# A change to a kernel

A Trainium2 kernel in Tile. Each change is traced through the code before it is run; then its result is given, and at the end why.

## The inputs

The reference program's inputs, by name, type and shape:

~~~text
x: float32 [16, 256, 128]
ctx_1024: float32 [16, 64, 128]
fside_BxSxS2_0: float32 [16, 256, 64]
mask_BxS2_ik0: int32 [16, 64]
mask_1x1xSxS2_ik0: int32 [1, 1, 256, 64]
mask_SxS2_bk1: bool [256, 64]
mask_BxS2_bf0: bool [16, 64]
g_xattn: float32 [4]
g_ffn: float32 [4]
L0_xattn_Wq_w: float32 [128, 128]
L0_xattn_Wq_b: float32 [128]
L0_xattn_Wk_w: float32 [128, 128]
L0_xattn_Wk_b: float32 [128]
L0_xattn_Wv_w: float32 [128, 128]
L0_xattn_Wv_b: float32 [128]
L0_xattn_Wo_w: float32 [128, 128]
L0_xattn_Wo_b: float32 [128]
L0_ffn_gate_w: float32 [8, 128]
L0_ffn_W1: float32 [8, 128, 512]
L0_ffn_b1: float32 [8, 512]
L0_ffn_W2: float32 [8, 512, 128]
L0_ffn_b2: float32 [8, 128]
L0_ffn_sW1: float32 [128, 512]
L0_ffn_sb1: float32 [512]
L0_ffn_sW2: float32 [512, 128]
L0_ffn_sb2: float32 [128]
L1_xattn_w_q: float32 [128, 128]
L1_xattn_b_q: float32 [128]
L1_xattn_w_k: float32 [128, 128]
L1_xattn_b_k: float32 [128]
L1_xattn_w_v: float32 [128, 128]
L1_xattn_b_v: float32 [128]
L1_xattn_w_o: float32 [128, 128]
L1_xattn_b_o: float32 [128]
L1_ffn_weight: float32 [128, 128]
L2_xattn_Wq: float32 [128, 128]
L2_xattn_bq: float32 [128]
L2_xattn_Wk: float32 [128, 128]
L2_xattn_bk: float32 [128]
L2_xattn_Wv: float32 [128, 128]
L2_xattn_bv: float32 [128]
L2_xattn_Wo: float32 [128, 128]
L2_xattn_bo: float32 [128]
L2_ffn_w_gate: float32 [128, 16]
L2_ffn_w_noise: float32 [128, 16]
L2_ffn_W1: float32 [16, 128, 256]
L2_ffn_b1: float32 [16, 256]
L2_ffn_W2: float32 [16, 256, 128]
L2_ffn_b2: float32 [16, 128]
L3_xattn_Wq: float32 [128, 128]
L3_xattn_bq: float32 [128]
L3_xattn_Wk: float32 [128, 128]
L3_xattn_bk: float32 [128]
L3_xattn_Wv: float32 [128, 128]
L3_xattn_bv: float32 [128]
L3_xattn_Wo: float32 [128, 128]
L3_xattn_bo: float32 [128]
L3_ffn_switch_w: float32 [128, 8]
L3_ffn_switch_b: float32 [8]
L3_ffn_w1: float32 [8, 128, 512]
L3_ffn_b1: float32 [8, 512]
L3_ffn_w2: float32 [8, 512, 128]
L3_ffn_b2: float32 [8, 128]
~~~

## The kernel

This version passes the check below.

~~~python
from contextlib import ExitStack
import concourse.bass as bass
import concourse.tile as tile
from concourse import mybir
from concourse._compat import with_exitstack
from concourse.masks import make_identity
F32 = mybir.dt.float32
BF16 = mybir.dt.bfloat16
I32 = mybir.dt.int32
U8 = mybir.dt.uint8
AF = mybir.ActivationFunctionType
ALU = mybir.AluOpType
AX = mybir.AxisListType
P = 128
B, S, D = 16, 256, 128
S2 = 64
H, DK = 16, 8
E, F, NF = 8, 512, 4
F2, NF2 = 256, 2
NBLK = 8
SCALE = float(1.0 / 8.0**0.5)
LN_EPS = 1e-5
NEG = -1.0e9
HUGE = 1.5e38
C_BQ, C_BK, C_SB1, C_B12 = 0, 4, 8, 12
NCOL = 14
R_BV, R_BO, R_B2L2, R_SB2, R_SWB, R_G = 0, 512, 1024, 1152, 1280, 1288
NROW = 1296
PK_W2, PK_B1, PK_B2 = F, 2 * F, 2 * F + NF
NPK = 2 * F + NF + D
NT = B * S // P
def sorted_tiles(k):
    n = k * NT + E - 1
    return n + n % 2
@with_exitstack
def flamingo_kernel(
    ctx: ExitStack,
    tc: tile.TileContext,
    x: bass.AP,
    ctxT: bass.AP,
    fsideT: bass.AP,
    mask1: bass.AP,
    mask1T: bass.AP,
    mask2: bass.AP,
    mask2T: bass.AP,
    mask3T: bass.AP,
    kpm3T: bass.AP,
    attn_w: bass.AP,
    cols: bass.AP,
    rows: bass.AP,
    gate_wT: bass.AP,
    pk_l0: bass.AP,
    sw1: bass.AP,
    sw2: bass.AP,
    tern_wT: bass.AP,
    w1_l2: bass.AP,
    w2_l2: bass.AP,
    switch_w: bass.AP,
    pk_l3: bass.AP,
    out: bass.AP,
):
    nc = tc.nc
    const = ctx.enter_context(tc.tile_pool(name="const", bufs=1))
    work = ctx.enter_context(tc.tile_pool(name="work", bufs=2))
    psum = ctx.enter_context(tc.tile_pool(name="psum", bufs=2, space=bass.MemoryType.PSUM))
    dram = ctx.enter_context(tc.tile_pool(name="dram", bufs=1, space=bass.MemoryType.DRAM))
    def cst(shape, name, dtype=F32, tag=None):
        return const.tile(shape, dtype, tag=tag or name, name=name)
    def wrk(shape, tag, bufs=2, dtype=F32):
        return work.tile(shape, dtype, tag=tag, name=tag, bufs=bufs)
    def ps_bank(dtype=F32):
        return psum.tile([P, 2048 // mybir.dt.size(dtype)], dtype, tag="bank", name="bank", bufs=8)
    xs = [cst([P, 2, D], f"x{b}") for b in range(B)]
    rows_sb = cst([P, NROW], "rows_sb")
    cols_sb = cst([P, NCOL], "cols_sb")
    ctx2 = cst([P, B, 2, S2], "ctx2")
    wa = cst([P, 16, P], "wa")
    nc.sync.dma_start(ctx2[:, :, 0, :], ctxT)
    nc.scalar.dma_start(wa[:, 0:4, :], attn_w[:, 0:4, :])
    nc.scalar.dma_start(rows_sb, rows.partition_broadcast(P))
    nc.scalar.dma_start(cols_sb, cols)
    def load_x(b):
        nc.sync.dma_start(xs[b], x[b].rearrange("(t p) d -> p t d", p=P))
    for b in range(4):
        load_x(b)
    gw0 = cst([P, E], "gw0")
    nc.scalar.dma_start(gw0, gate_wT)
    sw1_sb = cst([P, F], "sw1_sb")
    nc.scalar.dma_start(sw1_sb, sw1)
    sw2_sb = cst([P, NF, D], "sw2_sb")
    nc.scalar.dma_start(sw2_sb, sw2.rearrange("(c p) d -> p c d", p=P))
    for b in range(4, B):
        load_x(b)
    m2i = cst([P, 2, S2], "m2i", I32)
    nc.sync.dma_start(m2i, mask2.rearrange("(t p) k -> p t k", p=P))
    def load_by_key(dst, src):
        v = src.rearrange("(h k) n -> k h n", h=2)
        for g in range(4):
            nc.sync.dma_start(dst[32 * g : 32 * g + 32], v)
    m1c = cst([P, 2, B], "m1c", I32)
    load_by_key(m1c, mask1T)
    k3c = cst([P, 2, B], "k3c", U8)
    load_by_key(k3c, kpm3T)
    nc.sync.dma_start(wa[:, 4:16, :], attn_w[:, 4:16, :])
    twT = cst([P, P], "twT")
    nc.sync.dma_start(twT, tern_wT)
    w1_2 = cst([P, F2], "w1_2")
    nc.sync.dma_start(w1_2, w1_l2)
    w2_2 = cst([P, NF2, D], "w2_2")
    nc.sync.dma_start(w2_2, w2_l2.rearrange("(c p) d -> p c d", p=P))
    gw3 = cst([P, E], "gw3")
    nc.sync.dma_start(gw3, switch_w)
    zeros = cst([P, D], "zeros")
    nc.gpsimd.memset(zeros, 0.0)
    srt = {}
    for l, k in ((0, 2), (3, 1)):
        n = sorted_tiles(k)
        xd = dram.tile([n * P, D], F32, name=f"xsort{l}", tag=f"xsort{l}")
        yd = dram.tile([n * P, D], F32, name=f"ysort{l}", tag=f"ysort{l}")
        nc.scalar.dma_start(
            xd.rearrange("(n p) d -> p n d", p=P), zeros.unsqueeze(1).to_broadcast([P, n, D])
        )
        srt[l] = (k, n, xd, yd)
    ident = cst([P, P], "ident")
    make_identity(nc, ident)
    hmask = cst([P, H], "hmask")
    nc.gpsimd.memset(hmask, 1.0)
    nc.gpsimd.affine_select(
        out=hmask, in_=hmask, compare_op=ALU.is_ge, fill=0.0,
        base=0, pattern=[[-DK, H]], channel_multiplier=1,
    )
    nc.gpsimd.affine_select(
        out=hmask, in_=hmask, compare_op=ALU.is_ge, fill=0.0,
        base=DK - 1, pattern=[[DK, H]], channel_multiplier=-1,
    )
    mhalf = cst([P, 2], "mhalf")
    nc.gpsimd.memset(mhalf, -0.5)
    falling = cst([P, E], "falling")
    for e in range(E):
        nc.gpsimd.memset(falling[:, e : e + 1], float(E - e))
    ones = cst([P, P], "ones")
    nc.gpsimd.memset(ones, 1.0)
    before = cst([P, P], "before")
    nc.gpsimd.affine_select(
        out=before, in_=ones, compare_op=ALU.is_gt, fill=0.0,
        base=0, pattern=[[1, P]], channel_multiplier=-1,
    )
    carry = cst([P, E, NT], "carry")
    nc.gpsimd.memset(carry, 1.0)
    nc.gpsimd.memset(carry[:, :, 0:1], 0.0)
    nmax = sorted_tiles(2)
    starts = cst([1, nmax], "starts")
    nc.gpsimd.iota(
        starts, pattern=[[P, nmax]], base=0, channel_multiplier=0,
        allow_small_or_imprecise_dtypes=True,
    )
    vx0s = []
    for i in range(2):
        v = cst([P, 4, 4, 32], f"vx0_{i}")
        nc.gpsimd.memset(v, 0.0)
        vx0s.append(v)
    vxs = []
    for i in range(2):
        v = cst([P, 4, H // 2, 32], f"vx{i}")
        nc.gpsimd.memset(v, 0.0)
        for hl in range(2):
            nc.gpsimd.memset(v[64 * hl : 64 * hl + 64, :, :, 16 + hl : 17 + hl], 1.0)
        vxs.append(v)
    hmask4 = cst([P, 4], "hmask4")
    nc.vector.tensor_reduce(hmask4, hmask.rearrange("p (g j) -> p j g", j=4), AX.X, ALU.max)
    id32 = cst([P, 32], "id32")
    nc.vector.tensor_reduce(id32, ident.rearrange("p (g k) -> p k g", k=32), AX.X, ALU.max)
    ksel = cst([P, 2, 2, 2, 32], "ksel")
    nc.gpsimd.memset(ksel, 0.0)
    for h in range(2):
        nc.vector.tensor_copy(
            ksel[:, h, :, h, :], id32.unsqueeze(1).to_broadcast([P, 2, 32])
        )
    id32b = cst([P, 32], "id32b", BF16)
    nc.vector.tensor_copy(id32b, id32)
    kselb = cst([P, 2, 2, 2, 32], "kselb", BF16)
    nc.vector.tensor_copy(kselb, ksel)
    sel4 = cst([P, 4], "sel4")
    nc.vector.tensor_reduce(
        sel4, id32[:, 0:12].rearrange("p (c j) -> p j c", j=4), AX.X, ALU.max
    )
    msel = cst([P, 4, S2], "msel", BF16)
    nc.vector.tensor_scalar(
        msel, sel4.unsqueeze(2).to_broadcast([P, 4, S2]), -1.0, None, ALU.mult
    )
    identb = cst([P, P], "identb", BF16)
    nc.vector.tensor_copy(identb, ident)
    mx3s = []
    for i in range(3):
        m = cst([P, 2, 4, 32], f"mx3_{i}", BF16)
        nc.gpsimd.memset(m, 0.0)
        mx3s.append(m)
    nc.vector.tensor_copy(ctx2[:, :, 1, :], ctx2[:, :, 0, :])
    tg = cst([P, 8], "tg")
    nc.scalar.activation(tg, rows_sb[:, R_G : R_G + 8], AF.Tanh)
    def early_late(name):
        return cst([P, NBLK * 512], name, tag="early_late")
    xnT_all = early_late("xnT_all").rearrange("p (k n) -> p k n", n=512)
    fill1s = []
    def tg_attn(l):
        return tg[:, l : l + 1]
    def tg_ffn(l):
        return tg[:, 4 + l : 5 + l]
    def wq(l):
        return wa[:, 4 * l, :]
    def wk(l):
        return wa[:, 4 * l + 1, :]
    def wv(l):
        return wa[:, 4 * l + 2, :]
    def wo(l):
        return wa[:, 4 * l + 3, :]
    bks = cst([P, 4], "bks")
    nc.vector.tensor_scalar(bks, cols_sb[:, C_BK : C_BK + 4], SCALE, None, ALU.mult)
    tgbo = cst([P, 4, D], "tgbo")
    def scale_wo(l):
        nc.gpsimd.tensor_scalar(wo(l), wo(l), tg_attn(l), None, ALU.mult)
        nc.gpsimd.tensor_scalar(
            tgbo[:, l, :], rows_sb[:, R_BO + l * D : R_BO + (l + 1) * D], tg_attn(l), None, ALU.mult
        )
    def layernorm(xb, xn):
        st = wrk([P, 2, 6], "ln_st", 3)
        mv = wrk([P, 2, 2], "ln_mv", 3)
        ve = wrk([P, 2], "ln_ve", 3)
        rs = wrk([P, 2], "ln_rs", 3)
        for j in range(2):
            nc.vector.bn_stats(st[:, j, :], xb[:, j, :])
            nc.vector.bn_aggr(mv[:, j, :], st[:, j, :])
        nc.gpsimd.tensor_scalar(ve, mv[:, :, 1], LN_EPS, None, ALU.add)
        nc.gpsimd.tensor_tensor(rs, ve, mhalf, ALU.pow)
        for j in range(2):
            nc.vector.tensor_scalar(
                xn[:, j, :], xb[:, j, :], mv[:, j, 0:1], rs[:, j : j + 1], ALU.subtract, ALU.mult
            )
    def add_to_x(b, ps):
        nc.vector.tensor_tensor(xs[b], xs[b], ps, ALU.add)
    kv = {}
    def k_prep(l):
        kt = wrk([P, B, S2], "kt", 2)
        for i in range(2):
            ps = ps_bank()
            nc.tensor.matmul(
                ps.rearrange("p (b k) -> p b k", k=S2),
                wk(l),
                ctx2[:, 8 * i : 8 * i + 8, 0, :],
                start=True,
                stop=True,
            )
            nc.scalar.activation(
                kt[:, 8 * i : 8 * i + 8, :].rearrange("p b k -> p (b k)"),
                ps, AF.Identity, bias=bks[:, l : l + 1], scale=SCALE,
            )
        if l == 1:
            nc.gpsimd.tensor_tensor(kt, kt, late["keep1"], ALU.mult)
        kv[l] = kt
    def bv(l):
        return rows_sb[:, R_BV + l * D : R_BV + (l + 1) * D]
    def v_prep0(pair):
        pv = ps_bank()
        for i in range(2):
            nc.tensor.matmul(
                pv[half(i), 0:P], ctx2[:, 2 * pair + i, 0, :], wv(0), start=True, stop=True
            )
        blocks = vx0s[pair % 2].rearrange("p g j (e d) -> p g (j e) d", d=DK)
        nc.vector.tensor_tensor(
            blocks[:, :, 0::5, :],
            pv[:, 0:P].rearrange("p (g j d) -> p g j d", j=4, d=DK),
            bv(0).rearrange("p (g j d) -> p g j d", j=4, d=DK),
            ALU.add,
        )
    def v_prep(l, q):
        pv = ps_bank().rearrange("p (j n) -> p j n", n=P)
        for j in range(4):
            nc.tensor.matmul(
                pv[:, j, :],
                ctx2[:, 4 * q + j].rearrange("p r k -> p (r k)"),
                wv(l),
                start=True,
                stop=True,
            )
        for hl in range(2):
            rng = slice(64 * hl, 64 * hl + 64)
            nc.vector.tensor_tensor(
                vxs[q % 2][rng, :, :, hl * DK : (hl + 1) * DK],
                pv.rearrange("p j (c h d) -> p j c h d", h=2, d=DK)[rng, :, :, hl, :],
                bv(l).rearrange("p (c h d) -> p c h d", h=2, d=DK)[rng, :, hl, :]
                .unsqueeze(1)
                .to_broadcast([64, 4, H // 2, DK]),
                ALU.add,
            )
    def attn_prep(l, b):
        kexp = wrk([P, 4, S2], "kexp4", 5)
        nc.gpsimd.tensor_tensor(
            kexp,
            kv[l][:, b, :].unsqueeze(1).to_broadcast([P, 4, S2]),
            hmask4.unsqueeze(2).to_broadcast([P, 4, S2]),
            ALU.mult,
        )
        xn = wrk([P, 2, D], "xn")
        layernorm(xs[b], xn)
        nc.gpsimd.tensor_tensor(
            xs[b], xs[b], tgbo[:, l, :].unsqueeze(1).to_broadcast([P, 2, D]), ALU.add
        )
        pt = ps_bank()
        for j in range(2):
            nc.tensor.transpose(pt[:, j * P : (j + 1) * P], xn[:, j, :], ident)
        xnT = wrk([P, 2 * P], "xnT_a")
        nc.scalar.copy(xnT, pt[:, 0 : 2 * P])
        pq = ps_bank()
        nc.tensor.matmul(pq[:, 0 : 2 * P], wq(l), xnT, start=True, stop=True)
        qT = wrk([P, 2 * P], "qT", 5)
        bq = cols_sb[:, C_BQ + l : C_BQ + l + 1]
        if l == 2:
            nc.vector.scalar_tensor_tensor(
                qT, pq[:, 0 : 2 * P], bq, late["some2"], ALU.add, ALU.mult
            )
        else:
            nc.scalar.activation(qT, pq[:, 0 : 2 * P], AF.Identity, bias=bq)
        fill = None
        if l == 1:
            fill = fill1s[b % 5]
            load_by_key(fill, fsideT[b])
            for h in range(2):
                nc.gpsimd.tensor_scalar(
                    fill[:, h, :], fill[:, h, :],
                    late["keep1c"][:, h, b : b + 1], late["pad1c"][:, h, b : b + 1],
                    ALU.mult, ALU.add,
                )
        elif l == 2:
            fill = late["fill2c"]
        elif l == 3:
            fill = wrk([P, 2, S], "fill3x", 5, BF16)
            for h in range(2):
                nc.gpsimd.tensor_scalar(
                    fill[:, h, :], late["fill3c"][:, h, :],
                    late["fill3b"][:, h, b : b + 1], None, ALU.min,
                )
        return qT, kexp, fill
    def strip(g):
        return slice(32 * g, 32 * g + 32)
    def half(j):
        return slice(64 * j, 64 * j + 64)
    def scores0(t, preps):
        sc = [ps_bank().rearrange("p (j q) -> p j q", q=P) for _ in range(4)]
        for j in range(4):
            for g in range(4):
                for i, (qT, kexp, _) in enumerate(preps):
                    nc.tensor.matmul(
                        sc[g][half(i), j, :],
                        kexp[strip(g), j, :],
                        qT[strip(g), t * P : (t + 1) * P],
                        start=True, stop=True,
                    )
        m4 = wrk([P, 4, P], "ov", 2)
        for g in range(4):
            nc.vector.tensor_reduce(
                m4[:, g, :], sc[g].rearrange("p j q -> p q j"), AX.X, ALU.max
            )
        nc.vector.tensor_tensor(m4[:, 0:2, :], m4[:, 0:2, :], m4[:, 2:4, :], ALU.max)
        nc.vector.tensor_tensor(m4[:, 0, :], m4[:, 0, :], m4[:, 1, :], ALU.max)
        ss = [wrk([P, NPK + 1], "wb", 6)[:, 0 : 8 * P] for _ in range(2)]
        for g in range(4):
            nc.vector.tensor_tensor(
                ss[g // 2].rearrange("p (g j q) -> p g j q", g=2, q=P)[:, g % 2],
                sc[g],
                m4[:, 0, :].unsqueeze(1).to_broadcast([P, 4, P]),
                ALU.subtract,
            )
        for s in ss:
            nc.scalar.activation(s, s, AF.Exp)
        return ss
    def divide0(ss):
        sm = wrk([P, 8 * P], "big", 4)
        nc.gpsimd.tensor_tensor(sm, ss[0], ss[1], ALU.add)
        n = 4 * P
        while n >= P:
            nc.vector.tensor_tensor(sm[:, 0:n], sm[:, 0:n], sm[:, n : 2 * n], ALU.add)
            n //= 2
        rc = wrk([P, P], "rc0")
        nc.vector.reciprocal(rc, sm[:, 0:P])
        for s in ss:
            s3 = s.rearrange("p (h q) -> p h q", q=P)
            nc.gpsimd.tensor_tensor(
                s3, s3, rc.unsqueeze(1).to_broadcast([P, 8, P]), ALU.mult
            )
    def values0(pair, t, ss, oTs):
        po = [ps_bank() for _ in range(2)]
        for j in range(4):
            for g in range(4):
                s4 = ss[g // 2].rearrange("p (g j q) -> p g j q", g=2, q=P)
                for i in range(2):
                    nc.tensor.matmul(
                        po[i][strip(g), 0:P],
                        vx0s[pair % 2][half(i), g, j, :],
                        s4[half(i), g % 2, j, :],
                        start=(j == 0), stop=(j == 3),
                    )
        for i in range(2):
            nc.scalar.copy(oTs[i][:, t * P : (t + 1) * P], po[i][:, 0:P])
    def attention0():
        n = B
        preps, at, oTs = {}, {}, {}
        for b in range(2):
            preps[b] = attn_prep(0, b)
        for u in range(n + 2):
            if u < n:
                at[u] = scores0(u % 2, [preps[u // 2 * 2 + i] for i in range(2)])
            if 0 <= u - 1 < n:
                divide0(at[u - 1])
            if u < n and u + 2 < n:
                preps[u + 2] = attn_prep(0, u + 2)
            v = u - 2
            if 0 <= v < n:
                pair, t = v // 2, v % 2
                if t == 0:
                    v_prep0(pair)
                    oTs[pair] = [wrk([P, S], "oTx", 4) for _ in range(2)]
                values0(pair, t, at.pop(v), oTs[pair])
                if t == 1:
                    for i in range(2):
                        project(0, 2 * pair + i, oTs[pair][i])
    def max_scores(l, b, prep):
        qT, kexp, fill = prep
        sc = [ps_bank() for _ in range(4)]
        i32 = id32 if l == 1 else id32b
        for t in range(2):
            ts = slice(t * P, (t + 1) * P)
            def out(g):
                return sc[g][:, t * 256 : (t + 1) * 256]
            for g in range(4):
                nc.tensor.matmul(
                    out(g), qT[strip(g), ts], kexp[strip(g)].rearrange("p h k -> p (h k)"),
                    start=True, stop=False,
                )
            for h in range(2):
                for g in range(4):
                    nc.tensor.matmul(
                        out(g).rearrange("p (h k) -> p h k", k=S2)[:, :, 32 * h : 32 * h + 32],
                        fill[strip(g), h, ts],
                        i32[strip(g)].unsqueeze(1).to_broadcast([32, 4, 32]),
                        start=False, stop=(h == 1),
                    )
        mx = wrk([P, 2, 4, 4], "mx", 3)
        for g in range(4):
            nc.vector.tensor_reduce(
                mx[:, :, g, :], sc[g].rearrange("p (t h k) -> p t h k", h=4, k=S2), AX.X, ALU.max
            )
        if l == 3:
            nc.vector.tensor_scalar(mx, mx, -HUGE / 1.5, None, ALU.max)
        m3 = mx3s[b % 3]
        for i in range(3):
            part = m3[:, :, :, 4 * i : 4 * i + 4]
            nc.gpsimd.tensor_copy(part, mx)
            if i < 2:
                nc.gpsimd.tensor_tensor(mx, mx, part, ALU.subtract)
        return m3
    def turn_max(m3):
        pm = ps_bank(BF16)
        for t in range(2):
            nc.tensor.transpose(
                pm[:, t * P : (t + 1) * P], m3[:, t].rearrange("p g c -> p (g c)"), identb
            )
        mT = wrk([P, S], "mT3", 2, BF16)
        nc.vector.tensor_copy(mT, pm[:, 0:S])
        return mT
    def exp_scores(l, b, prep, mT):
        qT, kexp, fill = prep
        sc = [ps_bank() for _ in range(4)]
        ks = ksel if l == 1 else kselb
        for i in range(2):
            def out(g):
                return sc[g][:, i * S : (i + 1) * S]
            for g in range(4):
                nc.tensor.matmul(
                    out(g),
                    kexp[strip(g), 2 * i : 2 * i + 2, :].rearrange("p h k -> p (h k)"),
                    qT[strip(g)],
                    start=True, stop=False,
                )
            for h in range(2):
                for g in range(4):
                    nc.tensor.matmul(
                        out(g),
                        ks[strip(g), h].rearrange("p h e k -> p (h e k)"),
                        fill[strip(g), h, :],
                        start=False, stop=False,
                    )
            for g in range(4):
                nc.tensor.matmul(
                    out(g),
                    msel[strip(g), 2 * i : 2 * i + 2, :].rearrange("p h k -> p (h k)"),
                    mT[strip(g)],
                    start=False, stop=True,
                )
        pTs = [wrk([P, NPK + 1], "wb", 6)[:, 0 : 4 * S] for _ in range(2)]
        for g in range(4):
            nc.scalar.activation(
                pTs[g // 2][:, (g % 2) * 512 : (g % 2 + 1) * 512], sc[g], AF.Exp
            )
        return pTs
    def values(b, pTs):
        po = ps_bank().rearrange("p (i q) -> p i q", q=S)
        for i in range(2):
            for g in range(4):
                c = 2 * g + i
                nc.tensor.matmul(
                    po[strip(g), i, :],
                    vxs[b // 4 % 2][:, b % 4, c, :],
                    pTs[c // 4][:, (c % 4) * S : (c % 4 + 1) * S],
                    start=True, stop=True,
                )
        ov = wrk([P, 2, S], "ov", 2)
        nc.scalar.copy(ov, po)
        return ov
    def divide(ov):
        pt = ps_bank().rearrange("p (t g i c) -> p t g i c", t=2, g=4, c=32)
        for t in range(2):
            for i in range(2):
                nc.tensor.transpose(pt[:, t, :, i, :], ov[:, i, t * P : (t + 1) * P], ident)
        pt = pt.rearrange("p t g i c -> p (t g i) c")
        rc = wrk([P, 16, 2], "rc")
        nc.vector.reciprocal(rc, pt[:, :, 16:18])
        o = wrk([P, 2, D], "o")
        nc.vector.tensor_tensor(
            o.rearrange("p t (c h d) -> p (t c) h d", h=2, d=DK),
            pt[:, :, 0:16].rearrange("p c (h d) -> p c h d", d=DK),
            rc.unsqueeze(3).to_broadcast([P, 16, 2, DK]),
            ALU.mult,
        )
        return o
    def turn_out(o):
        pt = ps_bank()
        for t in range(2):
            nc.tensor.transpose(pt[:, t * P : (t + 1) * P], o[:, t, :], ident)
        oT = wrk([P, S], "oTx", 4)
        nc.scalar.copy(oT, pt[:, 0:S])
        return oT
    def project(l, b, oT):
        py = ps_bank()
        for t in range(2):
            nc.tensor.matmul(
                py[:, t * D : (t + 1) * D], oT[:, t * P : (t + 1) * P], wo(l),
                start=True, stop=True,
            )
        add_to_x(b, py[:, 0 : 2 * D].rearrange("p (t d) -> p t d", d=D))
    def attention(l):
        preps, m3, at, ov, oo, oT = {}, {}, {}, {}, {}, {}
        mT = {}
        for i in range(-3, B + 3):
            if 0 <= i < B:
                at[i] = exp_scores(l, i, preps.pop(i), mT.pop(i))
            if 0 <= i + 2 < B:
                m3[i + 2] = max_scores(l, i + 2, preps[i + 2])
            if i % 4 == 3 and i // 4 + 1 < 4:
                v_prep(l, i // 4 + 1)
            if 0 <= i - 1 < B:
                ov[i - 1] = values(i - 1, at.pop(i - 1))
            if 0 <= i + 1 < B:
                mT[i + 1] = turn_max(m3.pop(i + 1))
            if 0 <= i - 2 < B:
                oT[i - 2] = turn_out(oo.pop(i - 2))
            if 0 <= i + 3 < B:
                preps[i + 3] = attn_prep(l, i + 3)
            if 0 <= i - 1 < B:
                oo[i - 1] = divide(ov.pop(i - 1))
            if 0 <= i - 2 < B:
                project(l, i - 2, oT.pop(i - 2))
    def ffn_norm(blk, keep=0):
        pt = ps_bank()
        for i in range(2):
            if keep:
                xn = xn_all[:, 4 * blk + 2 * i : 4 * blk + 2 * i + 2, :]
            else:
                xn = wrk([P, 2, D], "xn")
            layernorm(xs[2 * blk + i], xn)
            for j in range(2):
                k = 2 * i + j
                nc.tensor.transpose(pt[:, k * P : (k + 1) * P], xn[:, j, :], ident)
        xnT = xnT_all[:, blk, :] if keep == 2 else wrk([P, 512], "xnT_f")
        nc.scalar.copy(xnT, pt)
        return xnT
    def bc8(a):
        return a.unsqueeze(2).to_broadcast([P, 4, E])
    oh_all = [cst([P, E, NT], f"oh_all{i}") for i in range(2)]
    gate = [cst([P, NT], f"gate{i}") for i in range(2)]
    place = [cst([P, NT], f"place{i}", I32) for i in range(2)]
    expert = cst([1, sorted_tiles(2)], "expert", I32)
    xn_all = cst([P, NT, D], "xn_all")
    def router(l, blk, xnT):
        pl = ps_bank()
        for t in range(4):
            nc.tensor.matmul(
                pl[:, t * E : (t + 1) * E],
                xnT[:, t * P : (t + 1) * P],
                gw0 if l == 0 else gw3,
                start=True,
                stop=True,
            )
        pl3 = pl[:, 0 : 4 * E].rearrange("p (t e) -> p t e", e=E)
        pr = wrk([P, 4, E], "r_p")
        if l == 0:
            nc.vector.tensor_copy(pr, pl3)
        else:
            swb = rows_sb[:, R_SWB : R_SWB + E]
            nc.vector.tensor_tensor(pr, pl3, swb.unsqueeze(1).to_broadcast([P, 4, E]), ALU.add)
        mx = wrk([P, 4], "r_mx")
        nc.vector.tensor_reduce(mx, pr, AX.X, ALU.max)
        nc.vector.tensor_tensor(pr, pr, bc8(mx), ALU.subtract)
        nc.scalar.activation(pr, pr, AF.Exp)
        sm = wrk([P, 4], "r_sm")
        nc.vector.tensor_reduce(sm, pr, AX.X, ALU.add)
        rc = wrk([P, 4], "r_rc")
        nc.vector.reciprocal(rc, sm)
        nc.vector.tensor_tensor(pr, pr, bc8(rc), ALU.mult)
        def first_largest(p, n):
            m = wrk([P, 4], f"r_m{n}")
            nc.vector.tensor_reduce(m, p, AX.X, ALU.max)
            oh = wrk([P, 4, E], f"r_oh{n}")
            nc.vector.tensor_tensor(oh, p, bc8(m), ALU.is_equal)
            nc.vector.scalar_tensor_tensor(
                oh, oh, 2.0 * E, falling.unsqueeze(1).to_broadcast([P, 4, E]), ALU.mult, ALU.add
            )
            c = wrk([P, 4], f"r_c{n}")
            nc.vector.tensor_reduce(c, oh, AX.X, ALU.max)
            nc.vector.tensor_tensor(oh, oh, bc8(c), ALU.is_equal)
            return m, oh
        t4 = slice(4 * blk, 4 * blk + 4)
        def keep(k, oh, m):
            nc.vector.tensor_copy(oh_all[k][:, :, t4], oh.rearrange("p t e -> p e t"))
            nc.vector.tensor_tensor(
                gate[k][:, t4], m, tg_ffn(l).to_broadcast([P, 4]), ALU.mult
            )
        m1, oh1 = first_largest(pr, 1)
        if l == 3:
            keep(0, oh1, m1)
            return
        p2 = wrk([P, 4, E], "r_p2")
        nc.vector.scalar_tensor_tensor(p2, oh1, -2.0, pr, ALU.mult, ALU.add)
        m2, oh2 = first_largest(p2, 2)
        den = wrk([P, 4], "r_den")
        nc.vector.tensor_tensor(den, m1, m2, ALU.add)
        nc.vector.reciprocal(den, den)
        for m in (m1, m2):
            nc.vector.tensor_tensor(m, m, den, ALU.mult)
        keep(0, oh1, m1)
        keep(1, oh2, m2)
    def places(l):
        k, n, _, _ = srt[l]
        cnt = oh_all[0]
        if k == 2:
            cnt = wrk([P, E, NT], "rt_cnt", 1)
            nc.vector.tensor_tensor(cnt, oh_all[0], oh_all[1], ALU.add)
        flat = "p e t -> p (e t)"
        pr, pt = ps_bank(), ps_bank()
        W = E * NT
        nc.tensor.matmul(pt[:, 0:W], ones, cnt.rearrange(flat), start=True, stop=True)
        nc.tensor.matmul(pr[:, 0:W], before, cnt.rearrange(flat), start=True, stop=True)
        tot = wrk([P, E, NT], "rt_tot", 1)
        nc.vector.tensor_copy(tot.rearrange(flat), pt[:, 0:W])
        upto = wrk([P, E, NT], "rt_upto", 1)
        nc.vector.tensor_tensor_scan(
            upto.rearrange(flat), carry.rearrange(flat), tot.rearrange(flat), 0.0,
            ALU.mult, ALU.add,
        )
        padi = wrk([P, E], "rt_padi", 1, I32)
        nc.vector.tensor_scalar(padi, upto[:, :, NT - 1], float(P - 1), None, ALU.add)
        nc.vector.tensor_scalar(padi, padi, -P, None, ALU.bitwise_and)
        pad = wrk([P, E], "rt_pad", 1)
        nc.vector.tensor_copy(pad, padi)
        ends = wrk([P, E], "rt_ends", 1)
        nc.vector.tensor_tensor_scan(ends, ones[:, 0:E], pad, 0.0, ALU.mult, ALU.add)
        nc.vector.tensor_tensor(pad, ends, pad, ALU.subtract)
        nc.vector.tensor_tensor(upto, upto, tot, ALU.subtract)
        nc.vector.tensor_tensor(
            upto, upto, pad.unsqueeze(2).to_broadcast([P, E, NT]), ALU.add
        )
        nc.vector.tensor_tensor(
            upto.rearrange(flat), upto.rearrange(flat), pr[:, 0:W], ALU.add
        )
        pos = []
        for i in range(k):
            mine = wrk([P, E, NT], "rt_mine", 1)
            nc.vector.tensor_tensor(mine, upto, oh_all[i], ALU.mult)
            at = wrk([P, NT], "rt_at", 1)
            nc.vector.tensor_reduce(at, mine.rearrange("p e t -> p t e"), AX.X, ALU.add)
            nc.vector.tensor_copy(place[i], at)
            pos.append(place[i])
        past = wrk([1, nmax, E], "rt_past", 1)
        nc.vector.tensor_tensor(
            past[:, 0:n, :],
            starts[:, 0:n].unsqueeze(2).to_broadcast([1, n, E]),
            ends[0:1, :].unsqueeze(1).to_broadcast([1, n, E]),
            ALU.is_ge,
        )
        ex = wrk([1, nmax], "rt_ex", 1)
        nc.vector.tensor_reduce(ex[:, 0:n], past[:, 0:n, :], AX.X, ALU.add)
        nc.vector.tensor_scalar(expert[:, 0:n], ex[:, 0:n], float(E - 1), None, ALU.min)
        return pos
    def up(xnT, w1, b1_col, func):
        halves = []
        for i in range(2):
            h = wrk([P, 2, 512], "big", 4)
            for j in range(2):
                c = 2 * i + j
                ph = ps_bank()
                nc.tensor.matmul(
                    ph, w1[:, c * P : (c + 1) * P], xnT, start=True, stop=True
                )
                nc.scalar.activation(
                    h[:, j, :], ph, func, bias=cols_sb[:, b1_col + c : b1_col + c + 1]
                )
            halves.append(h)
        return halves
    def down(halves, w2):
        py = ps_bank().rearrange("p (t d) -> p t d", d=D)
        for t in range(4):
            for c in range(NF):
                nc.tensor.matmul(
                    py[:, t, :],
                    halves[c // 2][:, c % 2, t * P : (t + 1) * P],
                    w2[:, c, :],
                    start=(c == 0),
                    stop=(c == NF - 1),
                )
        return py
    def shared_expert(xnTs):
        sb2 = wrk([P, D], "s_b2", 1)
        nc.gpsimd.tensor_scalar(sb2, rows_sb[:, R_SB2 : R_SB2 + D], tg_ffn(0), None, ALU.mult)
        hs = up(xnTs[0], sw1_sb, C_SB1, AF.Gelu)
        for blk in range(NBLK):
            nxt = up(xnTs[blk + 1], sw1_sb, C_SB1, AF.Gelu) if blk + 1 < NBLK else None
            for b in (2 * blk, 2 * blk + 1):
                nc.gpsimd.tensor_tensor(
                    xs[b], xs[b], sb2.unsqueeze(1).to_broadcast([P, 2, D]), ALU.add
                )
            py = down(hs, sw2_sb)
            for i in range(2):
                add_to_x(2 * blk + i, py[:, 2 * i : 2 * i + 2, :])
            hs = nxt
    def moe(l, pk, func, mid):
        k, n, xd, yd = srt[l]
        xnTs = []
        for blk in range(NBLK):
            xnT = ffn_norm(blk, keep=k)
            router(l, blk, xnT)
            if l == 0:
                xnTs.append(xnT)
        pos = places(l)
        for t in range(NT):
            for i in range(k):
                ins = nc.gpsimd.indirect_dma_start(
                    out=xd,
                    out_offset=bass.IndirectOffsetOnAxis(ap=pos[i][:, t : t + 1], axis=0),
                    in_=xn_all[:, t, :],
                    in_offset=None,
                )
                tc.declare_no_dep(ins.ins, group=f"sc{l}", reason="rows are unique")
                tc.add_to_no_dep_group(f"sc{l}", ins.ins)
        if l == 0:
            shared_expert(xnTs)
            make_masks()
        def fetch(q):
            wb = [wrk([P, NPK + 1], "wb", 6) for _ in range(2)]
            for i in range(2):
                now = wb[i][0:1, NPK:].bitcast(I32)
                nc.gpsimd.tensor_copy(now, expert[0:1, 2 * q + i : 2 * q + i + 1])
                e = nc.sync.value_load(now, min_val=0, max_val=E - 1)
                nc.sync.dma_start(
                    wb[i][:, 0:NPK], pk[bass.ds(e, 1)].rearrange("o p c -> (o p) c")
                )
            xg = wrk([P, 2, D], "fill3x", 5)
            nc.sync.dma_start(
                xg, xd[2 * q * P : (2 * q + 2) * P, :].rearrange("(t p) d -> p t d", p=P)
            )
            return wb, xg
        def turn(xg):
            pt = ps_bank()
            for i in range(2):
                nc.tensor.transpose(pt[:, i * P : (i + 1) * P], xg[:, i, :], ident)
            xgT = wrk([P, 2 * P], "xnT_a")
            nc.vector.tensor_copy(xgT, pt[:, 0 : 2 * P])
            return xgT
        def widen(wb, xgT):
            h = wrk([P, 2, 512], "big", 4)
            for i in range(2):
                ph = ps_bank()
                for c in range(NF):
                    cs = slice(c * P, (c + 1) * P)
                    nc.tensor.matmul(
                        ph[:, cs], wb[i][:, cs], xgT[:, i * P : (i + 1) * P],
                        start=True, stop=True,
                    )
                for c in range(NF):
                    cs = slice(c * P, (c + 1) * P)
                    nc.scalar.activation(
                        h[:, i, cs], ph[:, cs], func,
                        bias=wb[i][:, PK_B1 + c : PK_B1 + c + 1],
                    )
            return h
        def narrow(q, wb, h):
            py = ps_bank().rearrange("p (t d) -> p t d", d=D)
            for i in range(2):
                for c in range(NF):
                    nc.tensor.matmul(
                        py[:, i, :],
                        h[:, i, c * P : (c + 1) * P],
                        wb[i][:, PK_W2 + c * D : PK_W2 + (c + 1) * D],
                        start=(c == 0),
                        stop=(c == NF - 1),
                    )
            y = wrk([P, 2, D], "ov", 2)
            for i in range(2):
                nc.vector.tensor_tensor(
                    y[:, i, :], py[:, i, :], wb[i][:, PK_B2 : PK_B2 + D], ALU.add
                )
            nc.sync.dma_start(
                yd[2 * q * P : (2 * q + 2) * P, :].rearrange("(t p) d -> p t d", p=P), y
            )
        nq = n // 2
        got = {q: fetch(q) for q in range(2)}
        xt = {0: turn(got[0][1])}
        hh = {}
        for q in range(nq + 1):
            if q + 2 < nq:
                got[q + 2] = fetch(q + 2)
            if q + 1 < nq:
                xt[q + 1] = turn(got[q + 1][1])
            if q < nq:
                hh[q] = widen(got[q][0], xt.pop(q))
            if q >= 1:
                narrow(q - 1, got.pop(q - 1)[0], hh.pop(q - 1))
        if mid is not None:
            mid()
        for t in range(NT):
            for i in range(k):
                yg = wrk([P, D], "yg", 4)
                nc.gpsimd.indirect_dma_start(
                    out=yg,
                    out_offset=None,
                    in_=yd,
                    in_offset=bass.IndirectOffsetOnAxis(ap=pos[i][:, t : t + 1], axis=0),
                )
                xt_ = xs[t // 2][:, t % 2, :]
                nc.vector.scalar_tensor_tensor(
                    xt_, yg, gate[i][:, t : t + 1], xt_, ALU.mult, ALU.add
                )
            if l == 3 and t % 2 == 1:
                b = t // 2
                nc.sync.dma_start(out[b].rearrange("(t p) d -> p t d", p=P), xs[b])
    def ffn_ternary(mid):
        ra = wrk([P, 1], "t_ra")
        nc.vector.tensor_reduce(ra, twT, AX.X, ALU.add, apply_absolute_value=True)
        pa = ps_bank()
        nc.tensor.matmul(pa[:, 0:1], ones, ra, start=True, stop=True)
        sc = wrk([P, 1], "t_sc")
        nc.vector.tensor_scalar(sc, pa[:, 0:1], 1.0 / (P * P), 1e-5, ALU.mult, ALU.max)
        ri = wrk([P, 1], "t_ri")
        nc.vector.reciprocal(ri, sc)
        st = wrk([P, 1], "t_st")
        nc.vector.tensor_tensor(st, sc, tg_ffn(1), ALU.mult)
        hi = wrk([P, P], "t_hi")
        nc.vector.tensor_scalar(hi, twT, ri, 0.5, ALU.mult, ALU.is_gt)
        lo = wrk([P, P], "t_lo")
        nc.vector.tensor_scalar(lo, twT, ri, -0.5, ALU.mult, ALU.is_lt)
        w = wrk([P, P], "t_w")
        nc.vector.tensor_tensor(w, hi, lo, ALU.subtract)
        nc.vector.tensor_scalar(w, w, st, None, ALU.mult)
        nxt = ffn_norm(0)
        for blk in range(NBLK):
            xnT = nxt
            if blk + 1 < NBLK:
                nxt = ffn_norm(blk + 1)
            py = ps_bank().rearrange("p (t d) -> p t d", d=D)
            for t in range(4):
                nc.tensor.matmul(
                    py[:, t, :], xnT[:, t * P : (t + 1) * P], w, start=True, stop=True
                )
            for i in range(2):
                add_to_x(2 * blk + i, py[:, 2 * i : 2 * i + 2, :])
            if blk == NBLK // 2:
                mid()
    def ffn_expert1(mid):
        nc.gpsimd.tensor_scalar(w2_2, w2_2, tg_ffn(2), None, ALU.mult)
        b2 = wrk([P, D], "e_b2")
        nc.gpsimd.tensor_scalar(
            b2, rows_sb[:, R_B2L2 : R_B2L2 + D], tg_ffn(2), None, ALU.mult
        )
        def front(blk):
            xnT = ffn_norm(blk)
            for i in range(2):
                nc.gpsimd.tensor_tensor(
                    xs[2 * blk + i],
                    xs[2 * blk + i],
                    b2.unsqueeze(1).to_broadcast([P, 2, D]),
                    ALU.add,
                )
            h = wrk([P, 2, 512], "big", 4)
            for c in range(NF2):
                ph = ps_bank()
                nc.tensor.matmul(
                    ph, w1_2[:, c * P : (c + 1) * P], xnT, start=True, stop=True
                )
                nc.scalar.activation(
                    h[:, c, :], ph, AF.Relu,
                    bias=cols_sb[:, C_B12 + c : C_B12 + c + 1],
                )
            return h
        nxt = front(0)
        for blk in range(NBLK):
            h = nxt
            if blk + 1 < NBLK:
                nxt = front(blk + 1)
            py = ps_bank().rearrange("p (t d) -> p t d", d=D)
            for t in range(4):
                for c in range(NF2):
                    nc.tensor.matmul(
                        py[:, t, :],
                        h[:, c, t * P : (t + 1) * P],
                        w2_2[:, c, :],
                        start=(c == 0),
                        stop=(c == NF2 - 1),
                    )
            for i in range(2):
                add_to_x(2 * blk + i, py[:, 2 * i : 2 * i + 2, :])
            if blk == NBLK // 2:
                mid()
    late = {}
    def make_masks():
        late_sb = early_late("late")
        for i in range(5):
            fill1s.append(
                late_sb[:, 512 * i : 512 * i + 512].rearrange("p (h q) -> p h q", h=2)
            )
        some2 = late_sb[:, 2560 : 2560 + S]
        keep1 = wrk([P, B, S2], "big", 4)
        m1i = wrk([P, B * S2], "big", 4, I32)
        nc.sync.dma_start(m1i, mask1.partition_broadcast(P))
        nc.vector.tensor_scalar(
            keep1, m1i.rearrange("p (b k) -> p b k", k=S2), 0, None, ALU.not_equal
        )
        keep1c = cst([P, 2, B], "keep1c")
        nc.vector.tensor_scalar(keep1c, m1c, 0, None, ALU.not_equal)
        pad1c = cst([P, 2, B], "pad1c")
        nc.vector.tensor_scalar(pad1c, m1c, 0, NEG, ALU.is_equal, ALU.mult)
        m2c = wrk([P, 2, S], "big", 4, I32)
        load_by_key(m2c, mask2T)
        m3c = wrk([P, 2, S], "big", 4, U8)
        load_by_key(m3c, mask3T)
        fill2c = cst([P, 2, S], "fill2c", BF16)
        nc.vector.tensor_scalar(fill2c, m2c, 0, NEG, ALU.is_equal, ALU.mult)
        m2f = wrk([P, 2, S2], "m2f", 1)
        nc.vector.tensor_scalar(m2f, m2i, 0, None, ALU.not_equal)
        some = wrk([P, 2], "some", 1)
        nc.vector.tensor_reduce(some, m2f, AX.X, ALU.max)
        some_b = wrk([P, 2, P], "some_b", 1)
        nc.vector.tensor_copy(some_b, some.unsqueeze(2).to_broadcast([P, 2, P]))
        pt = ps_bank()
        for t in range(2):
            nc.tensor.transpose(pt[:, t * P : (t + 1) * P], some_b[:, t, :], ident)
        nc.vector.tensor_copy(some2, pt[:, 0:S])
        fill3c = cst([P, 2, S], "fill3c", BF16)
        nc.vector.tensor_scalar(fill3c, m3c, 0, -HUGE, ALU.not_equal, ALU.mult)
        fill3b = cst([P, 2, B], "fill3b")
        nc.vector.tensor_scalar(fill3b, k3c, 0, -HUGE, ALU.not_equal, ALU.mult)
        late.update(
            keep1=keep1, keep1c=keep1c, pad1c=pad1c, fill2c=fill2c, some2=some2,
            fill3c=fill3c, fill3b=fill3b,
        )
    scale_wo(0)
    k_prep(0)
    nc.gpsimd.tensor_scalar(sw2_sb, sw2_sb, tg_ffn(0), None, ALU.mult)
    attention0()
    for l in range(1, 4):
        scale_wo(l)
    moe(0, pk_l0, AF.Gelu, mid=lambda: k_prep(1))
    attention(1)
    ffn_ternary(mid=lambda: k_prep(2))
    attention(2)
    ffn_expert1(mid=lambda: k_prep(3))
    attention(3)
    moe(3, pk_l3, AF.Gelu_apprx_tanh, mid=None)
def _arranged(i):
    import numpy as np
    def a(name):
        return np.asarray(i[name])
    attn = [
        ("L0_xattn_", "Wq_w Wk_w Wv_w Wo_w", "Wq_b Wk_b Wv_b Wo_b"),
        ("L1_xattn_", "w_q w_k w_v w_o", "b_q b_k b_v b_o"),
        ("L2_xattn_", "Wq Wk Wv Wo", "bq bk bv bo"),
        ("L3_xattn_", "Wq Wk Wv Wo", "bq bk bv bo"),
    ]
    ws = [a(pre + w).T for pre, names, _ in attn for w in names.split()]
    bs = [[a(pre + n) for n in names.split()] for pre, _, names in attn]
    cols = (
        [b[0][None] for b in bs]
        + [b[1][None] for b in bs]
        + [
            a("L0_ffn_sb1").reshape(-1, P),
            a("L2_ffn_b1")[1].reshape(-1, P),
        ]
    )
    rows = (
        [b[2] for b in bs]
        + [b[3] for b in bs]
        + [a("L2_ffn_b2")[1], a("L0_ffn_sb2"), a("L3_ffn_switch_b"), a("g_xattn"), a("g_ffn")]
    )
    def packed(w1, b1, w2, b2):
        return np.concatenate(
            [
                a(w1),
                a(w2).reshape(E, NF, P, D).transpose(0, 2, 1, 3).reshape(E, P, NF * D),
                a(b1).reshape(E, NF, P).transpose(0, 2, 1),
                np.broadcast_to(a(b2)[:, None, :], (E, P, D)),
            ],
            axis=2,
        )
    return {
        "x": a("x"),
        "ctxT": a("ctx_1024").transpose(2, 0, 1),
        "fsideT": a("fside_BxSxS2_0").transpose(0, 2, 1),
        "mask1": a("mask_BxS2_ik0").reshape(-1),
        "mask1T": a("mask_BxS2_ik0").T,
        "mask2": a("mask_1x1xSxS2_ik0")[0, 0],
        "mask2T": a("mask_1x1xSxS2_ik0")[0, 0].T,
        "mask3T": a("mask_SxS2_bk1").T,
        "kpm3T": a("mask_BxS2_bf0").T,
        "attn_w": np.stack(ws, axis=1),
        "cols": np.concatenate(cols, axis=0).T,
        "rows": np.concatenate(rows),
        "gate_wT": a("L0_ffn_gate_w").T,
        "pk_l0": packed("L0_ffn_W1", "L0_ffn_b1", "L0_ffn_W2", "L0_ffn_b2"),
        "sw1": a("L0_ffn_sW1"),
        "sw2": a("L0_ffn_sW2"),
        "tern_wT": a("L1_ffn_weight").T,
        "w1_l2": a("L2_ffn_W1")[1],
        "w2_l2": a("L2_ffn_W2")[1],
        "switch_w": a("L3_ffn_switch_w"),
        "pk_l3": packed("L3_ffn_w1", "L3_ffn_b1", "L3_ffn_w2", "L3_ffn_b2"),
    }
def kernel(**inputs):
    import numpy as np
    import concourse.bacc as bacc
    from concourse.bass_utils import run_bass_kernel_spmd
    nc = bacc.Bacc("TRN2", target_bir_lowering=False, num_devices=1)
    arrays, args = {}, []
    for name, arr in _arranged(inputs).items():
        arr = np.ascontiguousarray(arr)
        arrays[f"in_{name}_dram"] = arr
        args.append(
            nc.dram_tensor(
                f"in_{name}_dram", arr.shape, mybir.dt.from_np(arr.dtype), kind="ExternalInput"
            ).ap()
        )
    args.append(nc.dram_tensor("out_0_dram", (B, S, D), F32, kind="ExternalOutput").ap())
    with tile.TileContext(nc) as tc:
        flamingo_kernel(tc, *args)
    r = run_bass_kernel_spmd(nc, [arrays], core_ids=[0])
    return r.results[0]["out_0_dram"]
~~~

## The check

Each version is built for the chip and then run in the instruction-level simulator with its race detector on. The run must end, and the outputs must be finite and agree with the reference within bounds. A version can fail by a data race, a semaphore race, a deadlock, NaN or inf, wrong values, a read of memory that it has not written, or a refusal by the build. The simulator fills memory that was never written with NaN and refuses most reads of bytes that still belong to an earlier tile. Tile gives a tile its slot at its first write; tiles of one tag take their slots in the order in which the code first writes them, while other ready work may be reordered; a deadlock over slots is found when the kernel is built. The race detector takes semaphore waits and drains, with what follows from them, as order. Queue order serves between TensorE's matmuls and transposes, except in the row-tile case below; on another engine it does not order a compute instruction's write after an earlier compute instruction's read, whatever the distance. It also counts as data races, when nothing orders them, two engines on one PSUM bank and 32-partition quadrant, reads included; two matmuls from different row tiles of one tiling mode into one bank and quadrant; and two Pool instructions in which different Q7 cores both read or both write the same 16 partitions, the cores being counted from each operand's start partition. A wait on an engine's compute instruction covers its earlier compute instructions. Most reads of SBUF or PSUM bytes last written under another tensor's name are refused, padding included.

## Change 1, to the kernel above

~~~diff
--- before.py
+++ after.py
@@ -117,9 +117,6 @@
         n = sorted_tiles(k)
         xd = dram.tile([n * P, D], F32, name=f"xsort{l}", tag=f"xsort{l}")
         yd = dram.tile([n * P, D], F32, name=f"ysort{l}", tag=f"ysort{l}")
-        nc.scalar.dma_start(
-            xd.rearrange("(n p) d -> p n d", p=P), zeros.unsqueeze(1).to_broadcast([P, n, D])
-        )
         srt[l] = (k, n, xd, yd)
     ident = cst([P, P], "ident")
     make_identity(nc, ident)
~~~

### Trace

1. The diff has one hunk. In the setup loop `for l, k in ((0, 2), (3, 1))` it removes the `nc.scalar.dma_start` that filled `xsort{l}` with zeros. It touches the DRAM tiles `xsort0` and `xsort3`; `ysort0`, `ysort3`, `srt[l]`, tags and shapes stay. The tile `zeros` keeps its memset and loses its only reader.

2. Sizes. NT = 16*256/128 = 32. `sorted_tiles(2)` = 64+7 = 71, plus 71%2 = 1, gives 72 tiles, so `xsort0` has 9216 rows. `sorted_tiles(1)` = 32+7 = 39, plus 1, gives 40 tiles, so `xsort3` has 5120 rows.

3. Who still writes `xd`? Only the scatter in `moe`: `out=xd`, `out_offset=...ap=pos[i][:, t : t + 1]`, `in_=xn_all[:, t, :]`. For l=0 it runs 32*2 = 64 times with 128 rows each, 8192 unique rows. For l=3 it runs 32 times, 4096 rows. At least 9216-8192 = 1024 rows of `xsort0` and 5120-4096 = 1024 rows of `xsort3` get no write.

4. Who reads `xd`? `fetch(q)` issues `nc.sync.dma_start(xg, xd[2 * q * P : (2 * q + 2) * P, :]...)`. `nq = n // 2` is 36 for l=0 and 20 for l=3. q=0 reads rows 0..255, q=18 reads 4608..4863, q=35 reads 8960..9215. Every row of the buffer is read.

5. Could the written rows be such that no gap is read? `padi` rounds each expert's count up to a multiple of 128 through `bitwise_and` with -P, and `ends` is the running sum. Padding over eight experts is at most 8*127 = 1016 rows, so the last place used is below 8192+1016 = 9208, less than 9216. Whatever the routing, 1024 rows stay unwritten, either between experts or at the tail, and step 4 covers both. The gap is certain on every input and schedule.

6. Does something else put bytes there first? `dram` has bufs=1 and a separate tag for each tile, and no earlier tile's contents are reused under the name. The ExternalInput tensors are other allocations. The unwritten rows therefore hold NaN in the simulator, as never-written memory.

7. Would the NaN stay harmless if the read were tolerated? `turn` transposes `xg` on TensorE with `ident`. As a matmul against the identity, a NaN row would reach other columns of `pt` if products are formed; the Trainium skill describes a transpose as a MATMUL with `transpose_mode` on, and does not say how NaN passes. In `widen` a NaN column of `xgT` gives a NaN column of `ph`, passed by the activation into `h`. In `narrow` it gives NaN rows of `y`, stored in `yd` at padding places. The final gather reads only rows named by `pos[i]`, so row-wise propagation alone would keep outputs clean. Still, NaN would turn up on the way, in SBUF and PSUM.

8. Which symptom comes first? The DMA in `fetch` is a direct DMA whose source includes never-written rows. The simulator's described behaviour is that such memory is filled with NaN, while the refusal applies to bytes of an earlier tile. The check lists both "NaN or inf" and "a read of memory that it has not written". The first consumer of the unwritten rows is this DMA into `xg`; the value check on the load would flag non-finite data. The cause is a read of unwritten memory, and its visible form is NaN met at that load.

9. Ordering around the removed block. The removed DMA was followed by the scatters, whose WAW dependency on it was tracked by Tile. With it gone, that wait goes too, but nothing else leaned on it: scatters depend on `place[i]` and `xn_all`, and `fetch` reads `xd` after the scatters through the ordinary read-after-write tracking. `declare_no_dep` exempts group `sc{l}` members from each other, and their rows are unique. No race appears.

10. Other leftovers. `zeros` has a writer and no reader; it has no slot contention since its tag is its own in bufs=1. The scalar queue has two DMAs fewer. No space grows and no operand changes, so the build has nothing new to refuse.

11. Weighing. The unwritten rows are at least 1024 per buffer and are read on every schedule. The failure falls between NaN on the way and a never-written read; since never-written bytes are NaN-filled and the simulator meets them as non-finite values in a load, the forecast is NaN first, with the unwritten-read label close behind. A pass would need padding NaN to be tolerated throughout.

Verdict before the run: it produces NaN or inf (chance of passing: 6 in 100).

### Result

The version produced NaN or inf.

~~~text
NonfiniteError: xsort0_135 has 3200 nan elements, 9.765625%
~~~

## Trying a fix

Steps 3 to 5 found this fault: the scatter leaves 1024 rows of `xsort0` unwritten, yet `fetch` reads them all. The message's 3200 of 32768 elements (9.765625%) are 25 rows of one 256-row fetch. The patch zeroes only rows that can be padding, before the token scatters; `xsort3` has the same gap.

~~~diff
--- before.py
+++ after.py
@@ -118,4 +118,8 @@
         xd = dram.tile([n * P, D], F32, name=f"xsort{l}", tag=f"xsort{l}")
         yd = dram.tile([n * P, D], F32, name=f"ysort{l}", tag=f"ysort{l}")
+        nc.scalar.dma_start(
+            xd[k * NT * P : n * P, :].rearrange("(n p) d -> p n d", p=P),
+            zeros.unsqueeze(1).to_broadcast([P, n - k * NT, D]),
+        )
         srt[l] = (k, n, xd, yd)
     ident = cst([P, P], "ident")
@@ -146,4 +150,9 @@
     nc.gpsimd.memset(carry, 1.0)
     nc.gpsimd.memset(carry[:, :, 0:1], 0.0)
+    rowid = cst([P, 1], "rowid")
+    nc.gpsimd.iota(
+        rowid, pattern=[[1, 1]], base=0, channel_multiplier=1,
+        allow_small_or_imprecise_dtypes=True,
+    )
     nmax = sorted_tiles(2)
     starts = cst([1, nmax], "starts")
@@ -676,4 +685,8 @@
             upto, upto, pad.unsqueeze(2).to_broadcast([P, E, NT]), ALU.add
         )
+        gap = wrk([P, E], "rt_gap", 1, I32)
+        nc.vector.scalar_tensor_tensor(
+            gap, upto[:, :, NT - 1], rowid[:, 0:1], tot[:, :, NT - 1], ALU.add, ALU.add
+        )
         nc.vector.tensor_tensor(
             upto.rearrange(flat), upto.rearrange(flat), pr[:, 0:W], ALU.add
@@ -697,5 +710,5 @@
         nc.vector.tensor_reduce(ex[:, 0:n], past[:, 0:n, :], AX.X, ALU.add)
         nc.vector.tensor_scalar(expert[:, 0:n], ex[:, 0:n], float(E - 1), None, ALU.min)
-        return pos
+        return pos, gap
     def up(xnT, w1, b1_col, func):
         halves = []
@@ -747,5 +760,12 @@
             if l == 0:
                 xnTs.append(xnT)
-        pos = places(l)
+        pos, gap = places(l)
+        for e in range(E):
+            nc.gpsimd.indirect_dma_start(
+                out=xd,
+                out_offset=bass.IndirectOffsetOnAxis(ap=gap[:, e : e + 1], axis=0),
+                in_=zeros,
+                in_offset=None,
+            )
         for t in range(NT):
             for i in range(k):
~~~

Each expert's padding is at most 127 rows after its last token, so 128 zero rows from there cover it; the fixed 1024-row tail covers the rest. The highest index is at most 8192 + 889 + 127 = 9208, or 5112 for layer 3, both inside. Token scatters come later and stay ordered after the zero writes, which are outside their group. Risks are the new `iota`, about 64 bytes of SBUF beside a nearly full total, and the no-dependency group's handling of several earlier writers. Chance of passing: 84 in 100.

The patched version failed with a data race.

~~~text
RaceCondition: Single-core race (core 0)
WRITE(xsort0_135) without proper synchronization with prior op WRITE(xsort0_135) that updates DMASW0_49 to 16, but this WRITE only waited on DMASW0_49 >= 0. Both are SDMA packets (numbered per (queue, engine) ring, over the whole run, in the order their producers registered them): prior is packet #0 on SWDGE queue 0 (qPoolDynamic) engine 8; current is packet #1 on SWDGE queue 0 (qPoolDynamic) engine 1: different SDMA engines of one queue, and nothing but a waited semaphore orders packets across engines. Remedy: wait the earlier DMA's semaphore before issuing the later one, or keep every packet [cut]
[cut]
~~~

### A second try, on top of the first

The first fault no longer appears; the first patch fell short by bringing overlapping writes. Two packets of `qPoolDynamic` write `xsort0_135`: #0 on engine 8, #1 on engine 1, and the later waited only for `DMASW0_49 >= 0`. The rest is cut, so the pair is likely two of the new scatters of `zeros`, or one and a token scatter. Each wrote all 128 rows after an expert's last token, running over padding end, for all but the last expert into rows that other scatters write. Queue order does not order writes across engines. Disjoint rows need no order, as with the tokens. Exactly E * P = 1024 rows are free in either buffer, so the E scatters can cover padding and tail once each: an entry past its expert's end takes the next tail row. The fixed tail fill, which could overlap too, goes.

~~~diff
--- before.py
+++ after.py
@@ -118,8 +118,4 @@
         xd = dram.tile([n * P, D], F32, name=f"xsort{l}", tag=f"xsort{l}")
         yd = dram.tile([n * P, D], F32, name=f"ysort{l}", tag=f"ysort{l}")
-        nc.scalar.dma_start(
-            xd[k * NT * P : n * P, :].rearrange("(n p) d -> p n d", p=P),
-            zeros.unsqueeze(1).to_broadcast([P, n - k * NT, D]),
-        )
         srt[l] = (k, n, xd, yd)
     ident = cst([P, P], "ident")
@@ -685,8 +681,22 @@
             upto, upto, pad.unsqueeze(2).to_broadcast([P, E, NT]), ALU.add
         )
-        gap = wrk([P, E], "rt_gap", 1, I32)
-        nc.vector.scalar_tensor_tensor(
-            gap, upto[:, :, NT - 1], rowid[:, 0:1], tot[:, :, NT - 1], ALU.add, ALU.add
-        )
+        free = wrk([P, E], "rt_free", 1)
+        nc.vector.tensor_tensor(free, upto[:, :, NT - 1], tot[:, :, NT - 1], ALU.add)
+        nc.vector.tensor_tensor(pad, free, ends, ALU.subtract)
+        nc.vector.tensor_scalar(pad, pad, float(P), None, ALU.add)
+        tail = wrk([P, E], "rt_tail", 1)
+        nc.vector.tensor_tensor_scan(
+            tail, ones[:, 0:E], pad, float(-P), ALU.mult, ALU.add
+        )
+        nc.vector.tensor_scalar(
+            tail, tail, rowid[:, 0:1], ends[:, E - 1 : E], ALU.add, ALU.add
+        )
+        nc.vector.tensor_scalar(free, free, rowid[:, 0:1], None, ALU.add)
+        nc.vector.tensor_tensor(pad, free, ends, ALU.is_lt)
+        nc.vector.tensor_tensor(free, free, tail, ALU.subtract)
+        nc.vector.tensor_tensor(free, free, pad, ALU.mult)
+        nc.vector.tensor_tensor(free, free, tail, ALU.add)
+        gap = padi
+        nc.vector.tensor_copy(gap, free)
         nc.vector.tensor_tensor(
             upto.rearrange(flat), upto.rearrange(flat), pr[:, 0:W], ALU.add
@@ -762,5 +772,5 @@
         pos, gap = places(l)
         for e in range(E):
-            nc.gpsimd.indirect_dma_start(
+            ins = nc.gpsimd.indirect_dma_start(
                 out=xd,
                 out_offset=bass.IndirectOffsetOnAxis(ap=gap[:, e : e + 1], axis=0),
@@ -768,4 +778,6 @@
                 in_offset=None,
             )
+            tc.declare_no_dep(ins.ins, group=f"sc{l}", reason="rows are unique")
+            tc.add_to_no_dep_group(f"sc{l}", ins.ins)
         for t in range(NT):
             for i in range(k):
~~~

Every row of `xd` is now written exactly once, by a token or a zero scatter, and all these writes belong to the group that already holds unique rows, so `fetch` should wait for the new ones as for the old. The tail index ends at n * P - 1. Risks are the starting value -P in the scan, the reuse of `pad` and `padi`, and 32 more bytes of SBUF than the first try. These are small beside forms the kernel already uses. Chance of passing: 86 in 100.

The patched version passed the check.

The patch cures the fault: 1024 zero rows per buffer, disjoint from all token rows. Part of the change is given up, since zero writes return, now after routing and without the early start. `xsort3` is mended too. The first try's "zeroes only rows that can be padding" is false: its scatters also hit token rows. Its promise that the token scatters stay ordered after the zero writes was not borne out: the message shows two writes of `xsort0` without the needed wait, and does not show which. The racing pair was guessed, and no run settled it. The patched version was not run on a chip.

## Why change 1 failed

The deciding rule comes from the check's statement: unwritten memory is filled with NaN, and NaN or inf fails a version. NaN met in the sort buffer is enough, though the output is not named. Before the change the fill defined every row before the scatters, so block reads were safe.

The first repair's race has another rule: as the message puts it, nothing but a waited semaphore orders packets across engines. Scatters without such a wait need disjoint rows.

The harm of the unwritten rows to a chip is unclear. Their results go to `yd` rows that no `pos[i]` names, so row-wise garbage is dropped. `turn` however sends them through `nc.tensor.transpose` with `ident`, which the Trainium skill's "TensorE: Matmul & The Clock Gate" describes as `in.T @ identity`. If products are formed, leftover NaN or inf could spoil real tokens in the same tile. No run tested that.

The trace in hindsight. The forecast was right, and steps 3 to 5 decided it. Recounted, the 72 and 40 tiles of step 2, the 36 and 20 pairs, the 1024-row gap in each buffer and the 9208 bound hold. The result settles the doubt of step 8 between NaN and a refused read: the check reports NaN in the sort buffer. It leaves open step 7, how a transpose treats NaN. The patched version defines exactly the rows that steps 3 to 5 count as unwritten, and passes without the full fill. The race of the first try came from that repair's overlapping rows; it was not a second fault of the change.

To carry over. When a fill of a scatter target is removed, count the rows the scatter writes against the rows later read in whole blocks; padding between groups leaves gaps even when the padding's results are never gathered. If only the gaps are filled, keep their rows disjoint from the scattered ones, or write the fill first and wait for it before the scatter.
